# A change to a kernel

A Trainium2 kernel in raw Bass. Each change is traced through the code before it is run; then its result is given, and at the end why.

## The inputs

From the reference program:

~~~python
kernel_name = 'mk_macaron_d1_jaxref_r8_71fec9'
~~~

The reference program's inputs, by name, type and shape:

~~~text
L0_attn_x: float32 [4, 1024, 128]
L0_attn_norm1_scale: float32 [128]
L0_attn_norm2_scale: float32 [128]
L0_attn_Wq: float32 [128, 128]
L0_attn_bq: float32 [128]
L0_attn_Wk: float32 [128, 128]
L0_attn_bk: float32 [128]
L0_attn_Wv: float32 [128, 128]
L0_attn_bv: float32 [128]
L0_attn_Wg: float32 [128, 128]
L0_attn_bg: float32 [128]
L0_attn_Wo: float32 [128, 128]
L0_attn_bo: float32 [128]
L0_attn_router_W: float32 [128, 8]
L0_attn_router_b: float32 [8]
L0_attn_W1: float32 [8, 128, 512]
L0_attn_b1: float32 [8, 512]
L0_attn_W2: float32 [8, 512, 128]
L0_attn_b2: float32 [8, 128]
L0_ffn_router_w: float32 [16, 128]
L0_ffn_gate_up_w: float32 [16, 128, 256]
L0_ffn_down_w: float32 [16, 128, 128]
L0_ffn_shared_gate_w: float32 [256, 128]
L0_ffn_shared_up_w: float32 [256, 128]
L0_ffn_shared_down_w: float32 [128, 256]
~~~

## The kernel

This version passes the check below. Parts that the changes do not touch are left out, as marked.

~~~python
from contextlib import ExitStack
import numpy as np
import concourse.bass as bass
from concourse import mybir
P = 128
D = 128
BATCH = 4
SEQ_TILES = 8
TILES = BATCH * SEQ_TILES
TOKENS = TILES * P
LN_EPS = 1e-5
FFN_EXPERTS = 16
FFN_HID = 128
SHARED = 256
FFN_TILES = 2 * TOKENS // P + FFN_EXPERTS - 1
PAIRS = (FFN_TILES + 1) // 2
MOE_EXPERTS = 8
MOE_HID = 512
HID_CHUNKS = MOE_HID // P
CAPACITY = int(1.25 * (TOKENS / MOE_EXPERTS))
CAP_TILES = CAPACITY // P
MOE_TILES = MOE_EXPERTS * CAP_TILES
MOE_ROWS = MOE_TILES * P
assert CAP_TILES * P == CAPACITY
# ... lines 25 to 31 stand in the diff
DEN_EPS = 1e-6
F32 = mybir.dt.float32
BF16 = mybir.dt.bfloat16
F16 = mybir.dt.float16
I32 = mybir.dt.int32
ALU = mybir.AluOpType
ACT = mybir.ActivationFunctionType
AX = mybir.AxisListType.X
# ... lines 40 to 46 stand in the diff
for _name, _width in CONST_WIDTHS.items():
    CONST_AT[_name] = (_at, _at + _width)
    _at += _width
CONST_COLS = _at
CONST_FIRST = CONST_AT["restart"][0]
ID_SHIFT = TOKENS // 2
FAR = float(2 ** 20)
def constants():
    p = np.arange(P)
    c = {}
    c["ident"] = np.eye(P)
    c["headmask"] = (p[:, None] // DK == np.arange(D)[None] // DK)
    c["headcol"] = (p[:, None] // DK == np.arange(HEADS)[None])
    c["ones"] = np.ones((P, FFN_EXPERTS))
    c["rev"] = np.tile(FFN_EXPERTS - np.arange(FFN_EXPERTS), (P, 1))
# ... lines 62 to 67 stand in the diff
    angle = (np.arange(SEQ_TILES * P, dtype=np.float32)[:, None] * inv[None]).astype(np.float32)
    cos = np.cos(angle).reshape(SEQ_TILES, P, half).transpose(1, 0, 2)
    sin = np.sin(angle).reshape(SEQ_TILES, P, half).transpose(1, 0, 2)
    c["cos"] = np.concatenate([cos, cos], -1).reshape(P, -1)
    c["sin"] = np.concatenate([sin, -sin], -1).reshape(P, -1)
    c["minus_half"] = np.full((P, BATCH), -0.5)
    return np.concatenate([c[n].astype(np.float32) for n in CONST_WIDTHS], axis=1)
def constants16():
    p = np.arange(P)
    return np.concatenate([-1.0 * (p[:, None] >= p[None]), np.tile(p, (P, 1))], axis=1).astype(np.float16)
class Core:
    pass
class Linked:
    def __init__(self, eng, done):
        self.eng, self.done, self.n = eng, done, 0
    def __call__(self, ins):
        self.n += 1
        ins.then_inc(self.done, 1)
        self.eng.wait_ge(self.done, self.n)
class Scope:
    sems = []
    def __init__(self, nc, tag):
        self.nc, self.tag, self.stack = nc, tag, ExitStack()
# ... lines 91 to 94 left out
    def sb(self, name, shape, dt=F32):
        return self.stack.enter_context(self.nc.sbuf_tensor(f"{self.tag}_{name}", shape, dt))
    def ps(self, name, shape=(P, 512), dt=F32):
        return self.stack.enter_context(self.nc.psum_tensor(f"{self.tag}_{name}", list(shape), dt))
    def sem(self, name):
        Scope.sems.append(self.nc.alloc_semaphore(f"{self.tag}_{name}"))
        return Scope.sems[-1]
# ... lines 102 to 150 left out
        last = nc.vector.bn_stats(stats[:, b, :], x[:, b, :])
    link(last)
    for b in range(BATCH):
        last = nc.vector.bn_aggr(mean_var[:, b, :], stats[:, b, :])
    last.then_inc(ready, 1)
def top_two(nc, link, values, rev, one_hots, tops, scratch):
    same, first = scratch
# ... lines 158 to 163 left out
    for k in range(2):
        link(nc.vector.tensor_reduce(tops[k], values, axis=AX, op=ALU.max))
        link(nc.vector.tensor_tensor(same, values, by_row(tops[k]), ALU.is_equal))
        link(nc.vector.tensor_tensor(same, same, rank, ALU.mult))
        link(nc.vector.tensor_reduce(first, same, axis=AX, op=ALU.max))
        link(nc.vector.tensor_tensor(one_hots[k], rank, by_row(first), ALU.is_equal))
        if k == 0:
            link(nc.vector.scalar_tensor_tensor(values, one_hots[0], -1e30, values, ALU.mult, ALU.add))
class Returned:
    def __init__(self, s, rows, back_slot, gates):
        self.rows, self.back_slot, self.gates = rows, back_slot, gates
        self.got = [s.sb(f"back{k}", [P, 2, BATCH, D]) for k in range(2)]
        self.arrived = [s.sem(f"back_arrived{k}") for k in range(2)]
        self.started = 0
        self.used, self.half = s.sem("back_used"), s.sem("back_half")
    def gather_until(self, pool, count):
        for n in range(self.started, min(count, 2 * BATCH * SEQ_TILES)):
            j, (k, b) = n // (2 * BATCH), divmod(n % (2 * BATCH), BATCH)
            if j >= 2 and k == b == 0:
                pool.wait_ge(self.used, j - 1)
            t = SEQ_TILES * b + j
            pool.indirect_dma_start(
                out=self.got[j % 2][:, k, b, :], out_offset=None, in_=self.rows,
                in_offset=bass.IndirectOffsetOnAxis(ap=self.back_slot[:, k, t:t + 1], axis=0),
            ).then_inc(self.arrived[j % 2], 16)
        self.started = max(self.started, count)
    def add(self, nc, vec, x, j):
        vec.wait_ge(self.arrived[j % 2], 16 * 2 * BATCH * (j // 2 + 1))
        for k, done in enumerate((self.half, self.used)):
            for b in range(BATCH):
                t = SEQ_TILES * b + j
                last = nc.vector.scalar_tensor_tensor(
# ... lines 196 to 201 stand in the diff
            last = nc.tensor.matmul(down_ps[:, b * D:(b + 1) * D], hid[:, h, b * P:(b + 1) * P],
                                    core.shared_down[:, h, :], start=(h == 0), stop=(h == 1))
    return last
def ffn_front(nc, core, tag, combine=None, load=None):
    shared_steps = 0 if combine else SEQ_TILES - LATE
    lead = 1 if combine else 2
    choices_after = {2: (0, 2), 4: (2, 5), 6: (5, 7), 7: (7, 8)} if combine else {1: (0, 2), 3: (2, 4), 7: (4, 8)}
    with Scope(nc, tag) as s, nc.Block() as block:
# ... lines 210 to 218 left out
        same = s.sb("same", [P, BATCH, SEQ_TILES, FFN_EXPERTS])
        first = s.sb("first", [P, BATCH, SEQ_TILES])
        t_ps = [s.ps(f"t{k}") for k in range(2)]
        logits_ps, down_ps = s.ps("logits_ps"), s.ps("down_ps")
        gate_ps = [s.ps(f"gate_ps{k}") for k in range(2)]
        up_ps = [s.ps(f"up_ps{k}") for k in range(2)]
        stats_ready, rstd_ready, pool_step, vec_step = (s.sem(n) for n in ("stats_ready", "rstd_ready", "pool_step", "vec_step"))
        norm_ready, turned, turn_copied, logits_done, logits_read = (
            s.sem(n) for n in ("norm_ready", "turned", "turn_copied", "logits_done", "logits_read"))
# ... lines 228 to 240 stand in the diff
                sp.wait_ge(stored[k], 16 * (SEQ_TILES // 2))
        @block.gpsimd
        def _(pool):
# ... lines 244 to 252 stand in the diff
                    pool.wait_ge(norm_ready, j - 1)
                pool.tensor_tensor(rstd[j % 2][:], var_eps[:], core.c("minus_half"), ALU.pow).then_inc(rstd_ready, 1)
        @block.scalar
        def _(act):
            def copy_turned(j):
# ... lines 258 to 277 left out
        @block.vector
        def _(vec):
            link = Linked(vec, vec_step)
            vec.wait_ge(core.const_loaded, 16)
            def hidden(i, h):
# ... lines 283 to 286 left out
                nc.vector.tensor_tensor(hid[i % 2][:, h, :], gate[:, h, :], up_ps[h][:], ALU.mult).then_inc(hid_ready, 1)
# ... lines 288 to 299 left out
            def normalise(j):
                vec.wait_ge(rstd_ready, j + 1)
                if j >= 2:
                    vec.wait_ge(turned, j - 1)
                    vec.wait_ge(stored[j % 2], 16 * (j // 2))
# ... lines 305 to 332 left out
        def _(pe):
# ... lines 334 to 378 left out
def rank(nc, core, tag, pick, experts, tiles, capacity=None, load=None, late=()):
    cells = experts * TILES
    choices = 2 * TILES
    per_group = 8
    groups = choices // per_group
    pool_groups, act_groups = (1, 3, 6), (0, 2, 4, 5, 7)
    with Scope(nc, tag) as s, nc.Block() as block:
        both = s.sb("both", [P, experts, TILES], F16)
        upto = s.sb("upto", [P, experts, TILES])
        place = s.sb("place", [P, experts, TILES])
        work = s.sb("work", [P, experts, TILES])
        used_tiles, ends, base = (s.sb(n, [P, experts]) for n in ("used_tiles", "ends", "base"))
        rounded = s.sb("rounded", [P, experts], I32)
        picked = [s.sb(f"picked{k}", [P, TILES, experts]) for k in range(2)]
# ... lines 393 to 399 stand in the diff
        distance = [s.sb(f"distance{k}", [P, per_group, tiles], F16) for k in range(2)]
        minus_hi = s.sb("minus_hi", [P, choices])
# ... lines 402 to 407 stand in the diff
            up_ps, down_ps = [s.ps(f"up_ps{k}") for k in range(2)], s.ps("down_ps")
            up_done, hid_ready, down_done, x_updated = (s.sem(n) for n in ("up_done", "hid_ready", "down_done", "x_updated"))
        both_ready, counted, vec_step, hi_ready, lo_ready, hot_used, tokens_done = (
            s.sem(n) for n in ("both_ready", "counted", "vec_step", "hi_ready", "lo_ready", "hot_used", "tokens_done"))
        minus_hi_ready, act_step, act_hi_hot, pool_hi_hot = (s.sem(n) for n in ("minus_hi_ready", "act_step", "act_hi_hot", "pool_hi_hot"))
        whose_ready, whose_turned, tanh_done = (s.sem(n) for n in ("whose_ready", "whose_turned", "tanh_done"))
        by_expert = lambda ap: ap.rearrange("p t e -> p e t")
        flat = lambda ap: ap.rearrange("p e t -> p (e t)")
        @block.sync
        def _(sp):
            if load:
                load(sp)
        @block.scalar
        def _(act):
            if capacity is None:
                nc.scalar.activation(tanh[:], core.tops[:], ACT.Tanh, scale=0.5).then_inc(tanh_done, 1)
            act.wait_ge(core.rank_loaded, 16 * 2)
            act.wait_ge(minus_hi_ready, 1)
            for a, g in enumerate(act_groups):
                if a >= 2:
                    act.wait_ge(act_hi_hot, a - 1)
                for u in range(per_group):
                    n = g * per_group + u
                    last = nc.scalar.activation(distance[a % 2][:, u, :], core.const16[:, P:P + tiles], ACT.Abs, bias=minus_hi[:, n:n + 1])
                last.then_inc(act_step, 1)
                act.wait_ge(act_step, a + 1)
                nc.scalar.activation(hi_hot[g][:], distance[a % 2][:], ACT.Relu, scale=-1.0, bias=1.0).then_inc(act_hi_hot, 1)
        @block.gpsimd
        def _(pool):
            pool.wait_ge(place_ready, 1)
            pool.tensor_tensor(picked[1][:], pick[1], place[:].rearrange("p e t -> p t e"), ALU.mult).then_inc(pool_picked, 1)
            pool.wait_ge(hi_ready, 1)
            pool.wait_ge(core.rank_loaded, 16 * 2)
            for g in pool_groups:
                for u in range(per_group):
                    n = g * per_group + u
                    last = pool.tensor_scalar(hi_hot[g][:, u, :], core.const16[:, P:P + tiles], hi[:, n:n + 1], None, ALU.is_equal)
                last.then_inc(pool_hi_hot, 1)
        @block.vector
        def _(vec):
            link = Linked(vec, vec_step)
            def hidden(n):
                vec.wait_ge(up_done, n + 1)
                nc.vector.tensor_tensor(hid[:, n, :], core.late_gate[:, n, :], up_ps[n % 2][:], ALU.mult).then_inc(hid_ready, 1)
# ... lines 452 to 461 left out
            nc.vector.tensor_tensor(both[:], by_expert(pick[0]), by_expert(pick[1]), ALU.add).then_inc(both_ready, 1)
# ... lines 463 to 470 left out
            if capacity is None:
# ... lines 472 to 476 left out
                nc.vector.scalar_tensor_tensor(place[:], spread(base[:], TILES), float(P), place[:], ALU.mult, ALU.add).then_inc(place_ready, 1)
                vec.wait_ge(place_ready, 1)
                nc.vector.tensor_scalar(base[0:tiles, :], ends[0:tiles, :], core.c("part")[0:tiles, :], None,
                                        ALU.is_le, ALU.add, accum_out=whose[0:tiles, :]).then_inc(whose_ready, 1)
            else:
                link(nc.vector.tensor_scalar(work[:], place[:], float(capacity), FAR, ALU.is_ge, ALU.mult))
                link(nc.vector.tensor_tensor(place[:], place[:], work[:], ALU.add))
                nc.vector.tensor_tensor(place[:], place[:], spread(core.c("expert_base"), TILES), ALU.add).then_inc(place_ready, 1)
                vec.wait_ge(place_ready, 1)
            nc.vector.tensor_tensor(picked[0][:], pick[0], place[:].rearrange("p e t -> p t e"), ALU.mult).then_inc(picked_ready, 1)
            vec.wait_ge(picked_ready, 1)
            nc.vector.tensor_reduce(slot[:, 0, :], picked[0][:], axis=AX, op=ALU.add)
            vec.wait_ge(pool_picked, 1)
            link(nc.vector.tensor_reduce(slot[:, 1, :], picked[1][:], axis=AX, op=ALU.add))
            slots = slot[:].rearrange("p k t -> p (k t)")
# ... lines 492 to 494 left out
            nc.vector.tensor_copy(hi[:], hi_int[:]).then_inc(hi_ready, 1)
            nc.vector.tensor_scalar(minus_hi[:], hi_int[:], -1.0, None, ALU.mult).then_inc(minus_hi_ready, 1)
            link(nc.vector.tensor_copy(lo[:], lo_int[:]))
            for g in range(groups):
                if g >= 2:
                    vec.wait_ge(hot_used, g - 1)
                for u in range(per_group):
# ... lines 502 to 508 stand in the diff
                if 0 <= g - 3 and (g - 3) % 2 == 0 and (g - 3) // 2 < len(late):
                    update_x((g - 3) // 2)
            if capacity is None:
# ... lines 512 to 522 stand in the diff
                j, h = halves[n]
                if n >= 2:
                    pe.wait_ge(hid_ready, n - 1)
                nc.tensor.matmul(up_ps[n % 2][:], core.shared_up[:, h * P:(h + 1) * P], core.norm_t[:, j, :],
                                 start=True, stop=True).then_inc(up_done, 1)
# ... lines 528 to 531 left out
            if capacity is None:
                pe.wait_ge(whose_ready, 1)
                nc.tensor.matmul(whose_ps[0:1, 0:tiles], whose[0:tiles, :], core.c("ident")[0:tiles, 0:tiles],
# ... lines 535 to 537 left out
                up_of(1)
            for g in range(groups):
                pe.wait_ge(lo_ready, g + 1)
                for of, ready in ((pool_groups, pool_hi_hot), (act_groups, act_hi_hot)):
                    if g in of:
# ... lines 543 to 550 stand in the diff
                if g % 2 == 1 and g < 2 * len(late):
                    pe.wait_ge(hid_ready, g + 1)
                    if g >= 3:
                        pe.wait_ge(x_updated, g // 2)
                    shared_down_of(nc, core, hid[:, g - 1:g + 1, :], down_ps).then_inc(down_done, 1)
def ffn_experts(nc, core, tag, prepare=False):
    ring = 4
    width = lambda pair: min(2, FFN_TILES - 2 * pair)
    with Scope(nc, tag) as s, nc.Block() as block:
        rows = [s.sb(f"rows{k}", [P, 2, D]) for k in range(ring)]
# ... lines 561 to 565 left out
        t_ps = [s.ps(f"t_ps{k}") for k in range(2)]
        gu_ps = [s.ps(f"gu_ps{k}", [P, 2, 2 * FFN_HID]) for k in range(2)]
        ht_ps = [s.ps(f"ht_ps{k}") for k in range(2)]
        out_ps = [s.ps(f"out_ps{k}") for k in range(2)]
        arrived = [s.sem(f"arrived{k}") for k in range(ring)]
        stored = [s.sem(f"stored{k}") for k in range(2)]
        turned, turn_copied, gu_done, silu_done, hid_ready = (
            s.sem(n) for n in ("turned", "turn_copied", "gu_done", "silu_done", "hid_ready"))
        hid_turned, hid_copied, out_done, out_copied = (
            s.sem(n) for n in ("hid_turned", "hid_copied", "out_done", "out_copied"))
        stores = core.ffn_out_rows.rearrange("(a p) d -> p a d", p=P)
        if prepare:
            rest = s.sb("rest", [1, BIAS_COLS])
            bias_parts = s.sb("bias_parts", [1, 3, BIAS_COLS], BF16)
            split_step, bias_split, bias_stored = s.sem("split_step"), s.sem("bias_split"), s.sem("bias_stored")
        @block.gpsimd
        def _(pool):
            for i in range(PAIRS):
                if i >= ring:
                    pool.wait_ge(turned, i - ring + 1)
                for h in range(width(i)):
                    tile = 2 * i + h
                    pool.indirect_dma_start(
                        out=rows[i % ring][:, h, :], out_offset=None, in_=core.norm_rows,
                        in_offset=bass.IndirectOffsetOnAxis(ap=core.gather_id[:, tile:tile + 1], axis=0),
                    ).then_inc(arrived[i % ring], 16)
        @block.tensor
        def _(pe):
            expert = {}
            pe.wait_ge(core.experts_loaded, 16 * 2)
            for i in range(PAIRS + 3):
                if i < PAIRS:
                    pe.wait_ge(arrived[i % ring], 32 * (i // ring) + 16 * width(i))
# ... lines 599 to 618 left out
                if 0 <= q < PAIRS:
                    pe.wait_ge(hid_copied, q + 1)
                    if q >= 2:
                        pe.wait_ge(out_copied, q - 1)
# ... lines 623 to 627 left out
        def _(act):
            for i in range(PAIRS + 3):
                if i < PAIRS:
                    act.wait_ge(turned, i + 1)
                    if i >= 2:
                        act.wait_ge(gu_done, i - 1)
                    nc.scalar.activation(rows_t[i % 2][:, 0:width(i) * P], t_ps[i % 2][:, 0:width(i) * P], ACT.Copy).then_inc(turn_copied, 1)
                q = i - 1
                if 0 <= q < PAIRS:
                    act.wait_ge(gu_done, q + 1)
                    if q >= 2:
                        act.wait_ge(hid_ready, q - 1)
                    nc.scalar.activation(gate[q % 2][:, 0:width(q), :], gu_ps[q % 2][:, 0:width(q), 0:FFN_HID], ACT.Silu).then_inc(silu_done, 1)
                q = i - 3
                if 0 <= q < PAIRS:
                    act.wait_ge(out_done, q + 1)
                    if q >= 2:
                        act.wait_ge(stored[q % 2], 16 * (q // 2))
                    nc.scalar.activation(out[q % 2][:, 0:width(q), :], out_ps[q % 2][:, 0:width(q) * P].rearrange("p (h d) -> p h d", d=D),
                                         ACT.Copy).then_inc(out_copied, 1)
        @block.vector
        def _(vec):
# ... lines 650 to 657 left out
            for i in range(PAIRS + 2):
                q = i - 1
                if 0 <= q < PAIRS:
# ... lines 661 to 663 left out
                    nc.vector.tensor_tensor(hid[q % 2][:, 0:width(q), :], gate[q % 2][:, 0:width(q), :],
                                            gu_ps[q % 2][:, 0:width(q), FFN_HID:], ALU.mult).then_inc(hid_ready, 1)
# ... lines 666 to 669 left out
                        vec.wait_ge(out_done, q - 1)
                    nc.vector.tensor_copy(hid_t[q % 2][:, 0:width(q) * P], ht_ps[q % 2][:, 0:width(q) * P]).then_inc(hid_copied, 1)
        @block.sync
        def _(sp):
            if prepare:
# ... lines 675 to 682 stand in the diff
            for k in range(2):
                sp.wait_ge(stored[k], 16 * (PAIRS // 2))
class Ring:
    def __init__(self, s, name, plan):
        self.banks = [s.ps(f"{name}{k}") for k in range(2)]
        self.filled = [s.sem(f"{name}_filled{k}") for k in range(2)]
        self.emptied = [s.sem(f"{name}_emptied{k}") for k in range(2)]
        self.at = {use: divmod(n, 2) for n, use in enumerate(plan)}
# ... lines 691 to 706 left out
def attention(nc, core, tag, combine):
    S = SEQ_TILES
# ... lines 709 to 716 left out
    with Scope(nc, tag) as s, nc.Block() as block:
        back = Returned(s, *combine)
# ... lines 719 to 745 left out
        same = s.sb("same", [P, BATCH, S, MOE_EXPERTS])
# ... lines 747 to 750 left out
        ring = Ring(s, "ring", plan())
# ... lines 752 to 758 left out
        sig = {n: s.sem(n) for n in names}
        r2_stored = [s.sem(f"r2_stored{k}") for k in range(2)]
        rows = core.moe_rows.rearrange("(b j p) d -> j p b d", p=P, j=S)
# ... lines 762 to 765 left out
        def _(sp):
            for j in range(S):
                sp.wait_ge(sig["r2_ready"], j + 1)
                sp.dma_start(rows[j], r2[j % 2][:]).then_inc(r2_stored[j % 2], 16)
            for k in range(2):
                sp.wait_ge(r2_stored[k], 16 * (S // 2))
        @block.gpsimd
        def _(pool):
            link = Linked(pool, sig["pool_step"])
            half = core.c("minus_half")
            for i in range(first, end):
                j = i - 3
                if within(j):
# ... lines 779 to 782 left out
                    pool.tensor_tensor(rms2[:], mean_sq2[:], half, ALU.pow).then_inc(sig["rms2_ready"], 1)
                j = i + 2
                if within(j):
# ... lines 786 to 793 left out
                    pool.tensor_tensor(offset[j % 2][:], neg_mean[:], rms1[j % 2][:], ALU.mult).then_inc(sig["rms1_ready"], 1)
# ... lines 795 to 800 left out
        def _(act):
# ... lines 802 to 881 left out
        def _(vec):
# ... lines 883 to 889 left out
            def rotary(i, q):
# ... lines 891 to 896 left out
                nc.vector.tensor_tensor(two(sin_part), by_head, sin_of(i), ALU.mult).then_inc(sig["qk_read"], 1)
# ... lines 898 to 994 left out
        def _(pe):
# ... lines 996 to 1026 left out
            def project(j, q, bank, at, done, read):
# ... lines 1028 to 1036 left out
                last.then_inc(done, 1)
# ... lines 1038 to 1041 left out
            for i in range(first, end):
# ... lines 1043 to 1072 left out
                if within(i - 3):
                    ring.await_emptied(pe, "r2_t", i - 3)
                    ring.claim(pe, "logits", i - 3)
                    for b in range(BATCH):
                        last = nc.tensor.matmul(ring.bank("logits", i - 3)[:, b * MOE_EXPERTS:(b + 1) * MOE_EXPERTS],
# ... lines 1078 to 1087 left out
def moe_experts(nc, core, tag):
    half = CAPACITY // 2
    assert MOE_EXPERTS == SEQ_TILES
    split = 3
    parts = ((0, split), (split, CAP_TILES))
    with Scope(nc, tag) as s, nc.Block() as block:
        rows = [s.sb(f"rows{k}", [P, CAP_TILES, D]) for k in range(2)]
        rows_t = [s.sb(f"rows_t{k}", [P, CAPACITY]) for k in range(2)]
        hid = [s.sb(f"hid{k}", [P, HID_CHUNKS, CAPACITY]) for k in range(2)]
        out = [s.sb(f"out{k}", [P, CAP_TILES, D]) for k in range(2)]
        t_ps = [s.ps(f"t_ps{k}") for k in range(2)]
        hid_ps = [s.ps(f"hid_ps{k}") for k in range(4)]
        out_ps = [s.ps(f"out_ps{k}") for k in range(2)]
        arrived = [[s.sem(f"arrived{k}_{part}") for part in range(2)] for k in range(2)]
# ... lines 1102 to 1113 stand in the diff
                    n = e * CAP_TILES + t
                    pool.indirect_dma_start(
# ... lines 1116 to 1121 stand in the diff
                for k, (lo, hi) in enumerate(parts):
                    pe.wait_ge(arrived[e % 2][k], 16 * (hi - lo) * (e // 2 + 1))
                    if e >= 1:
                        pe.wait_ge(turn_copied, 2 * (e - 1) + k + 1)
                    for t in range(lo, hi):
                        last = nc.tensor.transpose(t_ps[k][:, (t - lo) * P:(t - lo + 1) * P], rows[e % 2][:, t, :], core.c("ident"))
                    last.then_inc(turned, 1)
            pe.wait_ge(core.moe_loaded, 16 * (1 + 2 * MOE_EXPERTS))
            turn(0)
            for e in range(MOE_EXPERTS):
                for u, (c, h) in enumerate(units):
# ... lines 1133 to 1136 left out
                    nc.tensor.matmul(hid_ps[n % 4][:, 0:half], core.w1[:, e, c * P:(c + 1) * P],
                                     rows_t[e % 2][:, h * half:(h + 1) * half], start=True, stop=True).then_inc(hid_done, 1)
                if e + 1 < MOE_EXPERTS:
                    turn(e + 1)
                pe.wait_ge(gelu_done, len(units) * (e + 1))
                for k, (lo, hi) in enumerate(parts):
                    if e >= 1:
                        pe.wait_ge(out_copied, 2 * (e - 1) + k + 1)
                    for t in range(lo, hi):
                        dst = out_ps[k][:, (t - lo) * D:(t - lo + 1) * D]
# ... lines 1147 to 1151 left out
        @block.scalar
        def _(act):
            act.wait_ge(core.moe_loaded, 16 * (1 + 2 * MOE_EXPERTS))
            for e in range(MOE_EXPERTS):
                for u, (c, h) in enumerate(units):
                    n = len(units) * e + u
                    act.wait_ge(hid_done, n + 1)
                    if u == 0 and e >= 2:
                        act.wait_ge(out_done, 2 * (e - 1))
                    bias = e * HID_CHUNKS + c
                    nc.scalar.activation(hid[e % 2][:, c, h * half:(h + 1) * half], hid_ps[n % 4][:, 0:half], ACT.Gelu,
                                         bias=core.b1[:, bias:bias + 1]).then_inc(gelu_done, 1)
        @block.vector
        def _(vec):
            def copy_turned(e):
                for k, (lo, hi) in enumerate(parts):
                    vec.wait_ge(turned, 2 * e + k + 1)
                    if e >= 2 and k == 0:
                        vec.wait_ge(hid_done, len(units) * (e - 1))
                    nc.vector.tensor_scalar(rows_t[e % 2][:, lo * P:hi * P], t_ps[k][:, 0:(hi - lo) * P], core.norm2[:], None, ALU.mult
                                            ).then_inc(turn_copied, 1)
            copy_turned(0)
            for e in range(MOE_EXPERTS):
                nc.vector.tensor_tensor(core.x[:, :, e, :], core.x[:, :, e, :], core.a1[:, :, e, :], ALU.add)
                if e + 1 < MOE_EXPERTS:
                    copy_turned(e + 1)
# ... lines 1178 to 1193 stand in the diff
        back = Returned(s, *combine)
        gate = s.sb("gate", [P, 2, BATCH * P])
        hid = [s.sb(f"hid{k}", [P, 2, BATCH * P]) for k in range(2)]
        gate_ps = [s.ps(f"gate_ps{k}") for k in range(2)]
        up_ps = [s.ps(f"up_ps{k}") for k in range(2)]
        down_ps = [s.ps(f"down_ps{k}") for k in range(2)]
        gate_done, up_done, silu_done, hid_ready, down_done, shared_added = (
            s.sem(n) for n in ("gate_done", "up_done", "silu_done", "hid_ready", "down_done", "shared_added"))
        out_stored = core.out_stored
        @block.gpsimd
        def _(pool):
            back.gather_until(pool, 2 * BATCH * SEQ_TILES)
        @block.scalar
        def _(act):
            for j in range(SEQ_TILES):
                for h in range(2):
                    act.wait_ge(gate_done, 2 * j + h + 1)
                    if j >= 1:
                        act.wait_ge(hid_ready, 2 * (j - 1) + h + 1)
                    nc.scalar.activation(gate[:, h, :], gate_ps[h][:], ACT.Silu).then_inc(silu_done, 1)
        @block.vector
        def _(vec):
            def hidden(j):
                for h in range(2):
                    vec.wait_ge(silu_done, 2 * j + h + 1)
                    vec.wait_ge(up_done, 2 * j + h + 1)
                    if h == 0 and j >= 2:
                        vec.wait_ge(down_done, j - 1)
                    nc.vector.tensor_tensor(hid[j % 2][:, h, :], gate[:, h, :], up_ps[h][:], ALU.mult).then_inc(hid_ready, 1)
            hidden(0)
            for j in range(SEQ_TILES):
                if j + 1 < SEQ_TILES:
                    hidden(j + 1)
                xj = core.x[:, :, j, :]
                vec.wait_ge(down_done, j + 1)
                nc.vector.scalar_tensor_tensor(
                    xj, down_ps[j % 2][:].rearrange("p (b d) -> p b d", d=D), 0.5, xj, ALU.mult, ALU.add
                ).then_inc(shared_added, 1)
                vec.wait_ge(shared_added, j + 1)
                back.add(nc, vec, xj, j)
        @block.tensor
        def _(pe):
            for i in range(SEQ_TILES + 1):
                for h in range(2 if i < SEQ_TILES else 0):
                    if i >= 1:
                        pe.wait_ge(silu_done, 2 * (i - 1) + h + 1)
                    nc.tensor.matmul(gate_ps[h][:], core.shared_gate[:, h * P:(h + 1) * P], core.norm_t[:, i, :],
                                     start=True, stop=True).then_inc(gate_done, 1)
                    if i >= 1:
                        pe.wait_ge(hid_ready, 2 * (i - 1) + h + 1)
                    nc.tensor.matmul(up_ps[h][:], core.shared_up[:, h * P:(h + 1) * P], core.norm_t[:, i, :],
                                     start=True, stop=True).then_inc(up_done, 1)
                q = i - 1
                if q >= 0:
                    pe.wait_ge(hid_ready, 2 * q + 2)
                    if q >= 2:
                        pe.wait_ge(shared_added, q - 1)
                    shared_down_of(nc, core, hid[q % 2], down_ps[q % 2]).then_inc(down_done, 1)
        @block.sync
        def _(sp):
            for j in range(SEQ_TILES):
                sp.wait_ge(back.used, j + 1)
                sp.dma_start(out_steps[j], core.x[:, :, j, :]).then_inc(out_stored, 16)
            sp.wait_ge(out_stored, 16 * SEQ_TILES)
def allocate(nc, stack):
    core = Core()
    def sb(name, shape, dt=F32):
        return stack.enter_context(nc.sbuf_tensor(f"core_{name}", shape, dt))
    core.x = sb("x", [P, BATCH, SEQ_TILES, D])
    core.a1 = sb("a1", [P, BATCH, SEQ_TILES, D])
    core.norm_t = core.a1[:].rearrange("p b j d -> p (b j d)").rearrange("p (j n) -> p j n", j=SEQ_TILES)
    core.const = sb("const", [P, CONST_COLS])
    core.gate_up = sb("gate_up", [P, FFN_EXPERTS, 2 * FFN_HID])
    core.down = sb("down", [P, FFN_EXPERTS, D])
    core.ffn_router = sb("ffn_router", [P, FFN_EXPERTS])
    core.shared_gate = sb("shared_gate", [P, SHARED])
    core.shared_up = sb("shared_up", [P, SHARED])
    core.shared_down = sb("shared_down", [P, 2, D])
    core.qkvg = sb("qkvg", [P, 4, D])
    core.wo = sb("wo", [P, D])
    core.norm1 = sb("norm1", [P, 1])
    core.norm2 = sb("norm2", [P, 1])
    core.moe_router = sb("moe_router", [P, MOE_EXPERTS])
    core.router_bias = sb("router_bias", [P, MOE_EXPERTS])
    core.b1 = sb("b1", [P, MOE_EXPERTS * HID_CHUNKS])
    core.w1 = sb("w1", [P, MOE_EXPERTS, MOE_HID])
    core.w2 = sb("w2", [P, MOE_EXPERTS, HID_CHUNKS, D])
    core.bias_row = sb("bias_row", [1, BIAS_COLS])
    core.bias3 = sb("bias3", [3, BIAS_COLS], BF16)
    core.const16 = sb("const16", [P, 2 * P], F16)
    core.zero = sb("zero", [P, D])
    core.ones16 = sb("ones16", [P, P], F16)
    core.ones_bf = sb("ones_bf", [3, P], BF16)
    core.pick_all = stack.enter_context(nc.sbuf_tensor("core_pick", [P, 2, TILES * FFN_EXPERTS], F32))
    core.late_gate = sb("late_gate", [P, 2 * LATE, BATCH * P])
    core.tops = sb("tops", [P, 2, TILES])
    core.logits = sb("logits", [P, TILES, MOE_EXPERTS])
    core.gates = sb("gates", [P, 2, TILES])
# ... lines 1292 to 1297 stand in the diff
    core.c = lambda name: core.const[:, CONST_AT[name][0]:CONST_AT[name][1]]
# ... lines 1299 to 1305 stand in the diff
    core.x_loaded = [sem(f"x_loaded{j}") for j in range(SEQ_TILES)]
    core.const_loaded, core.shared_loaded, core.rank_loaded = sem("const_loaded"), sem("shared_loaded"), sem("rank_loaded")
    core.experts_loaded, core.bias_loaded = sem("experts_loaded"), sem("bias_loaded")
    core.attention_loaded, core.moe_loaded = sem("attention_loaded"), sem("moe_loaded")
    core.out_stored = sem("out_stored")
def build(nc, w, x, out):
    Scope.sems = []
    with ExitStack() as stack:
# ... lines 1314 to 1320 stand in the diff
        ffn_experts(nc, core, "ffn1", prepare=True)
        free_semaphores(nc)
        attention(nc, core, "attn", ffn_back)
        rank(nc, core, "rank2", core.moe_pick, MOE_EXPERTS, MOE_TILES, CAPACITY)
        moe_experts(nc, core, "moe")
        ffn_front(nc, core, "front3", moe_back)
# ... lines 1327 to 1336 left out
def host_arrays(inputs):
    arrays = {"x": np.ascontiguousarray(inputs["L0_attn_x"]), "const": constants(), "const16": constants16()}
    for name, given in PLAIN.items():
        arrays[name] = np.ascontiguousarray(inputs[f"L0_attn_{given}"])
    b1 = arrays["b1"].reshape(MOE_EXPERTS * HID_CHUNKS, P)
    arrays["b1"] = np.ascontiguousarray(b1.T)
    for name, given in FFN_PLAIN.items():
        arrays[name] = np.ascontiguousarray(inputs[f"L0_ffn_{given}"])
    for name, given in FFN_TURNED.items():
        arrays[name] = np.ascontiguousarray(np.asarray(inputs[f"L0_ffn_{given}"]).T)
    return arrays
def kernel(**inputs):
# ... lines 1349 to 1357 left out
    got = run_bass_kernel_spmd(nc, [{f"in_{name}": a for name, a in arrays.items()}], core_ids=[0])
    return got.results[0]["result"]
~~~

## The check

Each version is built for the chip and then run in the instruction-level simulator with its race detector on. The run must end, and the outputs must be finite and agree with the reference within bounds. A version can fail by a data race, a semaphore race, a deadlock, NaN or inf, wrong values, a read of memory that it has not written, or a refusal by the build. The simulator fills memory that was never written with NaN and refuses most reads of bytes that still belong to an earlier tile.

## Change 1, to the kernel above

~~~diff
--- before.py
+++ after.py
@@ -25,7 +25,6 @@
 HEADS = 16
 DK = D // HEADS
 CHUNK = 64
-FRONT_AHEAD = 6
 LATE = 2
 ATTENTION_AHEAD = (3, 5, 5, 7, 8, 8, 8, 8)
 BIAS_COLS = 5 * D + MOE_EXPERTS * D
@@ -40,7 +39,7 @@
 CONST_WIDTHS = dict(
     ident=P, rev=FFN_EXPERTS, minus_half=BATCH,
     restart=FFN_EXPERTS * TILES, token_id=TILES, part=1, ones=FFN_EXPERTS,
-    expert_base=MOE_EXPERTS, headmask=D, headcol=HEADS, cos=SEQ_TILES * DK, sin=SEQ_TILES * DK,
+    expert_base=MOE_EXPERTS, token_code=TILES, empty_row=MOE_TILES, headmask=D, headcol=HEADS, cos=SEQ_TILES * DK, sin=SEQ_TILES * DK,
 )
 CONST_AT = {}
 _at = 0
@@ -62,6 +61,9 @@
     c["restart"] = np.tile((np.arange(FFN_EXPERTS * TILES) % TILES) != 0, (P, 1))
     c["token_id"] = P * np.arange(TILES)[None] + p[:, None] - ID_SHIFT
     c["part"] = p[:, None]
+    token = P * np.arange(TILES)[None] + p[:, None]
+    c["token_code"] = token - ID_SHIFT + (token >= ID_SHIFT)
+    c["empty_row"] = 2 * TOKENS + P * np.arange(MOE_TILES)[None] + p[:, None] - ID_SHIFT
     c["expert_base"] = np.tile(CAPACITY * np.arange(MOE_EXPERTS), (P, 1))
     half = DK // 2
     inv = (1.0 / 10000.0 ** (np.arange(half, dtype=np.float32) / half)).astype(np.float32)
@@ -196,6 +198,27 @@
                     x[:, b, :], self.got[j % 2][:, k, b, :], self.gates[:, k, t:t + 1], x[:, b, :], ALU.mult, ALU.add)
             last.then_inc(done, 1)
             vec.wait_ge(done, j + 1)
+class PairRows:
+    def __init__(self, s, rows, gates, depth):
+        self.steps = rows[0:2 * TOKENS, :].rearrange("(k b j p) d -> j p (k b) d", p=P, j=SEQ_TILES, k=2)
+        self.gates, self.depth = gates, depth
+        self.got = [s.sb(f"pair{k}", [P, 2, BATCH, D]) for k in range(depth)]
+        self.arrived = [s.sem(f"pair_arrived{k}") for k in range(depth)]
+        self.used, self.half = s.sem("pair_used"), s.sem("pair_half")
+    def load(self, sp, j):
+        if j >= self.depth:
+            sp.wait_ge(self.used, j - self.depth + 1)
+        sp.dma_start(self.got[j % self.depth][:].rearrange("p k b d -> p (k b) d"), self.steps[j]
+                     ).then_inc(self.arrived[j % self.depth], 16)
+    def add(self, nc, vec, x, j):
+        vec.wait_ge(self.arrived[j % self.depth], 16 * (j // self.depth + 1))
+        for k, done in enumerate((self.half, self.used)):
+            for b in range(BATCH):
+                t = SEQ_TILES * b + j
+                last = nc.vector.scalar_tensor_tensor(
+                    x[:, b, :], self.got[j % self.depth][:, k, b, :], self.gates[:, k, t:t + 1], x[:, b, :], ALU.mult, ALU.add)
+            last.then_inc(done, 1)
+            vec.wait_ge(done, j + 1)
 def shared_down_of(nc, core, hid, down_ps):
     for b in range(BATCH):
         for h in range(2):
@@ -228,13 +251,18 @@
         gate_done, up_done, silu_done, hid_ready, down_done, x_updated = (
             s.sem(n) for n in ("gate_done", "up_done", "silu_done", "hid_ready", "down_done", "x_updated"))
         stored = [s.sem(f"stored{k}") for k in range(2)]
-        back = Returned(s, *combine) if combine else None
+        back = PairRows(s, *combine, depth=4) if combine else None
         rows = core.norm_rows.rearrange("(b j p) d -> j p b d", p=P, j=SEQ_TILES)
         @block.sync
         def _(sp):
             if load:
                 load(sp)
+            if back:
+                for j in range(back.depth):
+                    back.load(sp, j)
             for j in range(SEQ_TILES):
+                if back and 1 <= j <= SEQ_TILES - back.depth:
+                    back.load(sp, j + back.depth - 1)
                 sp.wait_ge(norm_ready, j + 1)
                 sp.dma_start(rows[j], norm[j % 2][:]).then_inc(stored[j % 2], 16)
             for k in range(2):
@@ -244,9 +272,6 @@
             link = Linked(pool, pool_step)
             pool.wait_ge(core.const_loaded, 16)
             for j in range(SEQ_TILES):
-                if back:
-                    ahead = FRONT_AHEAD if j < SEQ_TILES - 2 else 2 * BATCH
-                    back.gather_until(pool, 2 * BATCH * (j + 1) + ahead)
                 pool.wait_ge(stats_ready, j + 1)
                 link(pool.tensor_scalar(var_eps[:], mean_var[j % 2][:, :, 1], LN_EPS, None, ALU.add))
                 if j >= 2:
@@ -393,7 +418,7 @@
         place_ready, picked_ready, pool_picked = s.sem("place_ready"), s.sem("picked_ready"), s.sem("pool_picked")
         slot = s.sb("slot", [P, 2, TILES])
         slot_int, hi_int, lo_int = (s.sb(n, [P, choices], I32) for n in ("slot_int", "hi_int", "lo_int"))
-        clamped = s.sb("clamped", [P, 2, TILES])
+        second, taken, beyond, target = (s.sb(n, [P, tiles]) for n in ("second", "taken", "beyond", "target"))
         hi, lo = s.sb("hi", [P, choices]), s.sb("lo", [P, choices])
         lo_hot = [s.sb(f"lo_hot{k}", [P, per_group, P], F16) for k in range(2)]
         hi_hot = [s.sb(f"hi_hot{g}", [P, per_group, tiles], F16) for g in range(groups)]
@@ -402,6 +427,8 @@
         whose = s.sb("whose", [P, 1])
         tanh = s.sb("tanh", [P, 2, TILES])
         behind_ps, total_ps, token_ps, whose_ps = (s.ps(n) for n in ("behind_ps", "total_ps", "token_ps", "whose_ps"))
+        second_ps = s.ps("second_ps") if capacity else None
+        code = core.c("token_code" if capacity else "token_id")
         if late:
             halves = [(j, h) for j in late for h in range(2)]
             hid = s.sb("hid", [P, len(halves), BATCH * P])
@@ -502,7 +529,7 @@
                     n = g * per_group + u
                     last = nc.vector.tensor_scalar(
                         lo_hot[g % 2][:, u, :], core.const16[:, P:], lo[:, n:n + 1],
-                        core.c("token_id")[:, n % TILES:n % TILES + 1], ALU.is_equal, ALU.mult)
+                        code[:, n % TILES:n % TILES + 1], ALU.is_equal, ALU.mult)
                 last.then_inc(lo_ready, 1)
                 if g < 2 * len(late):
                     hidden(g)
@@ -512,11 +539,19 @@
                 nc.vector.tensor_copy(core.back_slot[:], slot[:])
                 vec.wait_ge(whose_turned, 1)
                 nc.vector.tensor_scalar(core.expert_ids[:], whose_ps[0:1, 0:tiles], float(experts - 1), None, ALU.min)
+            vec.wait_ge(tokens_done, 1)
+            if capacity is None:
+                nc.vector.tensor_scalar(core.gather_id[:, 0:tiles], token_ps[:, 0:tiles], float(ID_SHIFT), None, ALU.add)
             else:
-                link(nc.vector.tensor_scalar(clamped[:], slot[:], float(experts * capacity), None, ALU.min))
-                nc.vector.tensor_copy(core.back_slot[:], clamped[:])
-            vec.wait_ge(tokens_done, 1)
-            nc.vector.tensor_scalar(core.gather_id[:, 0:tiles], token_ps[:, 0:tiles], float(ID_SHIFT), None, ALU.add)
+                link(nc.vector.tensor_copy(second[:], second_ps[:, 0:tiles]))
+                link(nc.vector.tensor_tensor(taken[:], second[:], token_ps[:, 0:tiles], ALU.add))
+                link(nc.vector.tensor_scalar(beyond[:], taken[:], 0.0, -1.0, ALU.is_gt, ALU.mult))
+                link(nc.vector.scalar_tensor_tensor(target[:], taken[:], float(ID_SHIFT), beyond[:], ALU.add, ALU.add))
+                nc.vector.tensor_copy(core.gather_id[:, 0:tiles], target[:])
+                nc.vector.tensor_scalar(second[:], second[:], 0.0, float(TOKENS), ALU.not_equal, ALU.mult)
+                link(nc.vector.scalar_tensor_tensor(taken[:], taken[:], 0.0, core.c("empty_row"), ALU.is_equal, ALU.mult))
+                link(nc.vector.tensor_tensor(target[:], target[:], second[:], ALU.add))
+                nc.vector.tensor_tensor(core.scatter_id[:, 0:tiles], target[:], taken[:], ALU.add)
         @block.tensor
         def _(pe):
             def up_of(n):
@@ -543,8 +578,10 @@
                         pe.wait_ge(ready, of.index(g) + 1)
                 for u in range(per_group):
                     n = g * per_group + u
-                    last = nc.tensor.matmul(token_ps[:, 0:tiles], lo_hot[g % 2][:, u, :], hi_hot[g][:, u, :],
-                                            start=(n == 0), stop=(n == choices - 1))
+                    of_second = capacity is not None and n >= TILES
+                    last = nc.tensor.matmul((second_ps if of_second else token_ps)[:, 0:tiles], lo_hot[g % 2][:, u, :], hi_hot[g][:, u, :],
+                                            start=(n == 0 or (of_second and n == TILES)),
+                                            stop=(n == choices - 1 or (capacity is not None and n == TILES - 1)))
                 last.then_inc(tokens_done if g == groups - 1 else hot_used, 1)
                 if g + 2 < 2 * len(late):
                     up_of(g + 2)
@@ -675,8 +712,10 @@
                 sp.wait_ge(bias_split, 1)
                 for k in range(3):
                     sp.dma_start(core.bias3[k:k + 1, :], bias_parts[:, k, :]).then_inc(bias_stored, 16)
-                sp.dma_start(core.moe_out_rows[MOE_ROWS:MOE_ROWS + P, :], core.zero[:]).then_inc(bias_stored, 16)
-                sp.wait_ge(bias_stored, 16 * 4)
+                for k in range(4):
+                    sp.dma_start(core.moe_pairs[k * TOKENS // 2:(k + 1) * TOKENS // 2, :].rearrange("(a p) d -> p a d", p=P),
+                                 core.zero[:].unsqueeze(1).to_broadcast([P, TILES // 2, D])).then_inc(bias_stored, 16)
+                sp.wait_ge(bias_stored, 16 * 7)
             for q in range(PAIRS):
                 sp.wait_ge(out_copied, q + 1)
                 sp.dma_start(stores[:, 2 * q:2 * q + width(q), :], out[q % 2][:, 0:width(q), :]).then_inc(stored[q % 2], 16)
@@ -1102,12 +1141,11 @@
         stored = [s.sem(f"stored{k}") for k in range(2)]
         turned, turn_copied, hid_done, gelu_done, out_done, out_copied = (
             s.sem(n) for n in ("turned", "turn_copied", "hid_done", "gelu_done", "out_done", "out_copied"))
-        stores = core.moe_out_rows[0:MOE_ROWS, :].rearrange("(e t p) d -> e p t d", p=P, t=CAP_TILES)
         units = [(c, h) for h in range(2) for c in range(HID_CHUNKS)]
         assert half <= split * P
         @block.gpsimd
         def _(pool):
-            for e in range(MOE_EXPERTS):
+            def gather(e):
                 if e >= 2:
                     pool.wait_ge(turned, 2 * (e - 1))
                 for t in range(CAP_TILES):
@@ -1116,6 +1154,23 @@
                         out=rows[e % 2][:, t, :], out_offset=None, in_=core.moe_rows,
                         in_offset=bass.IndirectOffsetOnAxis(ap=core.gather_id[:, n:n + 1], axis=0),
                     ).then_inc(arrived[e % 2][int(t >= split)], 16)
+            def scatter(e):
+                for k, (lo, hi) in enumerate(parts):
+                    pool.wait_ge(out_copied, 2 * e + k + 1)
+                    for t in range(lo, hi):
+                        n = e * CAP_TILES + t
+                        pool.indirect_dma_start(
+                            out=core.moe_pairs, out_offset=bass.IndirectOffsetOnAxis(ap=core.scatter_id[:, n:n + 1], axis=0),
+                            in_=out[e % 2][:, t, :], in_offset=None,
+                        ).then_inc(stored[e % 2], 16)
+            gather(0)
+            gather(1)
+            for e in range(MOE_EXPERTS):
+                if e + 2 < MOE_EXPERTS:
+                    gather(e + 2)
+                scatter(e)
+            for k in range(2):
+                pool.wait_ge(stored[k], 16 * CAP_TILES * (MOE_EXPERTS // 2))
         @block.tensor
         def _(pe):
             def turn(e):
@@ -1178,16 +1233,9 @@
                 for k, (lo, hi) in enumerate(parts):
                     vec.wait_ge(out_done, 2 * e + k + 1)
                     if k == 0 and e >= 2:
-                        vec.wait_ge(stored[e % 2], 16 * (e // 2))
+                        vec.wait_ge(stored[e % 2], 16 * CAP_TILES * (e // 2))
                     nc.vector.tensor_copy(out[e % 2][:, lo:hi, :], out_ps[k][:, 0:(hi - lo) * D].rearrange("p (t d) -> p t d", d=D)
                                           ).then_inc(out_copied, 1)
-        @block.sync
-        def _(sp):
-            for e in range(MOE_EXPERTS):
-                sp.wait_ge(out_copied, 2 * e + 2)
-                sp.dma_start(stores[e], out[e % 2][:]).then_inc(stored[e % 2], 16)
-            for k in range(2):
-                sp.wait_ge(stored[k], 16 * (MOE_EXPERTS // 2))
 def ffn_last(nc, core, tag, combine, out):
     out_steps = out.rearrange("b (j p) d -> j p b d", p=P)
     with Scope(nc, tag) as s, nc.Block() as block:
@@ -1292,6 +1340,7 @@
     core.moe_gates = sb("moe_gates", [P, 2, TILES])
     core.back_slot = sb("back_slot", [P, 2, TILES], I32)
     core.gather_id = sb("gather_id", [P, 2 * PAIRS], I32)
+    core.scatter_id = sb("scatter_id", [P, MOE_TILES], I32)
     core.expert_ids = sb("expert_ids", [1, 2 * PAIRS], I32)
     core.pick = [core.pick_all[:, k, :].rearrange("p (t e) -> p t e", e=FFN_EXPERTS) for k in range(2)]
     core.moe_pick = [core.pick_all[:, k, 0:TILES * MOE_EXPERTS].rearrange("p (t e) -> p t e", e=MOE_EXPERTS) for k in range(2)]
@@ -1299,7 +1348,7 @@
     core.norm_rows = nc.dram_tensor("norm_rows", [TOKENS, D], F32, kind="Internal").ap()
     core.ffn_out_rows = nc.dram_tensor("ffn_out_rows", [FFN_TILES * P, D], F32, kind="Internal").ap()
     core.moe_rows = nc.dram_tensor("moe_rows", [TOKENS, D], F32, kind="Internal").ap()
-    core.moe_out_rows = nc.dram_tensor("moe_out_rows", [MOE_ROWS + P, D], F32, kind="Internal").ap()
+    core.moe_pairs = nc.dram_tensor("moe_pairs", [2 * TOKENS + MOE_ROWS, D], F32, kind="Internal").ap()
     return core
 def add_semaphores(nc, core, stack):
     sem = lambda name: stack.enter_context(nc.semaphore(f"core_{name}"))
@@ -1314,7 +1363,7 @@
         core = allocate(nc, stack)
         add_semaphores(nc, core, stack)
         ffn_back = (core.ffn_out_rows, core.back_slot, core.gates)
-        moe_back = (core.moe_out_rows, core.back_slot, core.moe_gates)
+        moe_back = (core.moe_pairs, core.moe_gates)
         ffn_front(nc, core, "front1", load=lambda sp: load_first(sp, core, w, x))
         rank(nc, core, "rank1", core.pick, FFN_EXPERTS, 2 * PAIRS, load=lambda sp: load_rest(sp, core, w),
              late=range(SEQ_TILES - LATE, SEQ_TILES))
~~~

### Trace

1. Hunks in order:
 - `FRONT_AHEAD` is removed.
 - `CONST_WIDTHS` gains `token_code` (32 columns) and `empty_row` (40); `constants()` fills both.
 - New class `PairRows`: `depth` SBUF tiles, `pair_arrived{k}`, `pair_used`, `pair_half`.
 - `ffn_front`: `back` becomes `PairRows(depth=4)`; loads move to the sync queue; the pool gathers go.
 - `rank`: `clamped` is replaced by `second, taken, beyond, target`; new bank `second_ps` when `capacity` is given; `code` replaces `token_id`; tail arithmetic writes `gather_id` and `scatter_id`; second-choice matmuls go to `second_ps`.
 - `ffn_experts`: four zero stores to `moe_pairs`, `bias_stored` wait 16 * 7.
 - `moe_experts`: pool gathers and scatters; the sync block goes; the `stored` target is scaled by `CAP_TILES`.
 - `allocate`/`build`: `scatter_id`, `moe_pairs` of 2 * 4096 + 5120 = 13312 rows, `moe_back` of two members.

2. Constants. TOKENS = 4096, CAPACITY = 640, CAP_TILES = 5, MOE_TILES = 40, ID_SHIFT = 2048. `token - ID_SHIFT + (token >= ID_SHIFT)` gives -2048..-1 for the lower half and 1..2048 for the upper. Zero is never a code. Is each exact in the F16 `lo_hot`? Magnitudes reach 2048 = 2^11, where fp16 still holds every integer. The dictionary keys equal the keys of `c`, and both widths match. `token_code` and `empty_row` lie after `restart`, as `token_id` does. The constant loader is left out; `CONST_COLS` grows with the table, so a load running to the end covers them.

3. `rank2` matmuls. choices = 64, per_group = 8. n = 0 starts `token_ps`, n = 31 stops it; n = 32 starts `second_ps`, n = 63 stops it. Could the second start clear the first group's bits? The Trainium skill's PSUM page limits the clear to the output's own bank, and `second_ps` is a separate [P, 512] fp32 allocation. Banks: behind, total, token, whose, second = 5 in `rank2`. Where `late` adds three, `capacity` is None and the total is 7. With `capacity` None, `of_second` is False and the flags stay start at 0, stop at 63. `tokens_done` rises on the last matmul of g = 7, after every write to both banks.

4. Tail arithmetic, traced by value.
 - Token 0 as first choice: `token_ps` = -2048, second 0, `taken` = -2048, `beyond` = -0, target 0. Scatter 0.
 - Token 4095 as second choice: code 2048, `beyond` = -1, target 2048 + 2048 - 1 = 4095. Scatter 4095 + 4096 = 8191.
 - Empty slot i = 128 t + p: `taken` 0, target 2048, a readable row of `moe_rows`. `empty_row` = 8192 + i - 2048, so scatter = 8192 + i, at most 13311.
 Is every destination unique? Each (choice, token) holds at most one slot, and each empty slot has its own spare row. All 5120 rows are distinct and within 13312.

5. Hazards in that tail. `second[:]` is rewritten by an unlinked `tensor_scalar`, then read by `tensor_tensor(target, target, second)`. Between them stands `link(nc.vector.scalar_tensor_tensor(taken...))`, whose wait stops the engine until that later instruction completes; the queue is strict FIFO, and the skill's VectorE page names one intervening op as removing the stale read. The copy of `target` to `gather_id` is likewise two instructions before `target` is rewritten, behind the same wait. The final op reads `taken` and `target` after linked writes. Each instruction has at most one PSUM input: `second_ps` in the copy, `token_ps` in the add. No hazard remains.

6. Dropped choices. `slot` beyond capacity carries FAR, so its hi exceeds 39 and no `hi_hot` column matches. Its pair row then has no scatter and must hold zero. `k * TOKENS // 2` gives 0, 2048, 4096, 6144; each store covers 2048 rows as a = 16 = `TILES // 2` by 128. Rows 0..8191 are all zeroed. `core.zero` was already the source of a store at this place. The broadcast repeats only the source, which the DMA page allows. Increments: 3 + 4 = 7, and the wait is 16 * 7 before the block ends. The zero stores therefore precede all scatters.

7. `moe_experts` pool. Order: gather 0, gather 1, gather 2, scatter 0, gather 3, scatter 1, and so on. Could the scatter's wait starve the PE? gather(2) waits `turned` 2, from `turn(0)`; scatter(0) waits `out_copied` 1, 2, which need PE's e = 0 and `turn(1)`, whose gather is issued first. `turn(3)` runs at PE e = 2 and needs gather 3, which follows scatter 0 only. At e = 5, gather(7) waits `turned` 12, from `turn(5)`, already run during e = 4. scatter 6 and 7 end the loop. No cycle.

8. `out` slot reuse. At e = 2 vector waits `stored[0]` 16 * 5 * 1 = 80, which scatter(0)'s 3 + 2 DMAs produce. At e = 7 it waits `stored[1]` 240, three scatters. Scatter(e)'s increments begin only after `out_copied` for e, which follows that wait, so other increments cannot fill the count. Final wait: 16 * 5 * 4 = 320 on each, correct. The removed sync block's waits go with it.

9. Scatters in flight together are unordered among themselves, as the DMA page states. Do they touch the same DRAM bytes? By step 4 the rows are disjoint, so actual addresses do not clash. Whether the detector resolves indirect destinations per row is not printed. `scatter_id` is written in `rank2`, whose block ends before `moe`; the pool operands are SBUF and DRAM.

10. `PairRows`. Row index (k b j p): k * 4096 + b * 1024 + j * 128 + p, equal to scatter's token plus 4096 for the second choice with t = 8b + j. k's stride is four of b's, so `(k b)` merges into one step. Waits: load j = 0..3 free; at loop j = 1, load(4) waits `used` 1; at j = 4, load(7) waits `used` 4. `arrived[0]` is 16 for j = 0 and 32 for j = 4; the second load follows `used`, hence follows the first wait, so counts cannot mix.

11. Could the sync queue deadlock in `front3`? load(j + 3) at trip j waits for add(j - 1), after the prior trip waited `norm_ready` j, and normalisation of j - 1 needs that add. So the wait is already met. add(4) needs load(4), issued after `norm_ready` 1; add(7) needs load(7), issued after `norm_ready` 4. With `lead = 1` those normalisations come earlier. The vector main loop is left out, but `add(nc, vec, x, j)` keeps its signature. `stored` waits are unaffected, as store j - 2 precedes.

12. Space and other consumers. The visible core tensors total about 124 KiB; `front3` grows by 8 KiB for two more 4 KiB tiles, and `moe` holds about 36 KiB, so in these two blocks the usable 208 KiB is distant. `back_slot` is still written by `rank1`, and `Returned` still serves attention and `ffn_last`. Semaphores grow by two in `front3`; that total cannot be formed from the printed lines.

13. No fault was found. The riskiest access is the indirect scatter into `moe_pairs`: overlap is closed by the unique ids of `target` plus `second` plus `empty_row`, unwritten rows by the zero stores under `sp.wait_ge(bias_stored, 16 * 7)`, and the later read by the pool's closing `stored` waits. Residual risk is detector treatment of concurrent scatters. The forecast is a pass.

Verdict before the run: it passes the check (chance of passing: 82 in 100).

### Result

The version passed the check. It also gave the right result on a Trainium2 chip.

## Why change 1 passed

A near version failed with a data race:

~~~text
RaceCondition: Single-core race (core 0)
WRITE(moe_pairs) without proper synchronization with prior op WRITE(moe_pairs) that updates moe_stored1 to 128, but this WRITE only waited on moe_stored1 >= 80. Both are SDMA packets (numbered per (queue, engine) ring, over the whole run, in the order their producers registered them): prior is packet #190 on SWDGE queue 0 (qPoolDynamic) engine 0; current is packet #191 on SWDGE queue 0 (qPoolDynamic) engine 0: same ring (engine 0), but no packet from #190 up to (not including) #191 carries DMB or WB, and a bit on the later packet itself orders nothing before it. Remedy: DMB or WB on the earlie [cut]
[cut]
~~~

From that version to this one:

~~~diff
--- before.py
+++ after.py
@@ -40,5 +40,5 @@
     ident=P, rev=FFN_EXPERTS, minus_half=BATCH,
     restart=FFN_EXPERTS * TILES, token_id=TILES, part=1, ones=FFN_EXPERTS,
-    expert_base=MOE_EXPERTS, token_code=TILES, empty_row=1, headmask=D, headcol=HEADS, cos=SEQ_TILES * DK, sin=SEQ_TILES * DK,
+    expert_base=MOE_EXPERTS, token_code=TILES, empty_row=MOE_TILES, headmask=D, headcol=HEADS, cos=SEQ_TILES * DK, sin=SEQ_TILES * DK,
 )
 CONST_AT = {}
@@ -64,5 +64,5 @@
     token = P * np.arange(TILES)[None] + p[:, None]
     c["token_code"] = token - ID_SHIFT + (token >= ID_SHIFT)
-    c["empty_row"] = 2 * TOKENS + p[:, None] - ID_SHIFT
+    c["empty_row"] = 2 * TOKENS + P * np.arange(MOE_TILES)[None] + p[:, None] - ID_SHIFT
     c["expert_base"] = np.tile(CAPACITY * np.arange(MOE_EXPERTS), (P, 1))
     half = DK // 2
@@ -550,5 +550,5 @@
                 nc.vector.tensor_copy(core.gather_id[:, 0:tiles], target[:])
                 nc.vector.tensor_scalar(second[:], second[:], 0.0, float(TOKENS), ALU.not_equal, ALU.mult)
-                link(nc.vector.tensor_scalar(taken[:], taken[:], 0.0, core.c("empty_row")[:, 0:1], ALU.is_equal, ALU.mult))
+                link(nc.vector.scalar_tensor_tensor(taken[:], taken[:], 0.0, core.c("empty_row"), ALU.is_equal, ALU.mult))
                 link(nc.vector.tensor_tensor(target[:], target[:], second[:], ALU.add))
                 nc.vector.tensor_tensor(core.scatter_id[:, 0:tiles], target[:], taken[:], ALU.add)
@@ -1349,5 +1349,5 @@
     core.ffn_out_rows = nc.dram_tensor("ffn_out_rows", [FFN_TILES * P, D], F32, kind="Internal").ap()
     core.moe_rows = nc.dram_tensor("moe_rows", [TOKENS, D], F32, kind="Internal").ap()
-    core.moe_pairs = nc.dram_tensor("moe_pairs", [2 * TOKENS + P, D], F32, kind="Internal").ap()
+    core.moe_pairs = nc.dram_tensor("moe_pairs", [2 * TOKENS + MOE_ROWS, D], F32, kind="Internal").ap()
     return core
 def add_semaphores(nc, core, stack):
~~~

The place that could most easily break is the row for an empty slot. The five scatters of one expert are issued with no wait between any two inside a part, and between the two parts only with a wait on `out_copied`, which does not wait for the earlier scatters to land, so their destination rows must differ. Here empty slot i = 128·t + p goes to row 8192 + i, through `c["empty_row"] = 2 * TOKENS + P * np.arange(MOE_TILES)[None] + p[:, None] - ID_SHIFT` and a `moe_pairs` of `2 * TOKENS + MOE_ROWS` rows. Used slots have one row per choice and token.

The near version lacked the tile term and had only P spare rows, so empty slots on the same partition of different tiles shared row 8192 + p. Its message has a prior write that brings `moe_stored1` to 128 and a later write that waited only for 80. 128 is eight DMAs: five from e = 1 and three from e = 3. The 80 is the vector wait before `out` is reused, reached through `out_copied`. The pair is likely the scatters of t = 2 and t = 3 of e = 3.

The deciding rule is in the Trainium skill's DMA page, and the message agrees: the writes of two DMAs on the same engine and queue are not ordered. The spare rows are never read back, since `PairRows` takes `rows[0:2 * TOKENS, :]`; the near version's effect on a chip was not run.

The trace in hindsight. The forecast was right. Step 4 decided it with distinct rows up to 13311, and step 9 applied that to unordered scatters. Step 5's "two instructions before `target` is rewritten" is false: the rewrite is the third instruction after the copy; two stand between, and the wait still covers it. Step 12's "about 36 KiB" recounts to 35 KiB; its 124 KiB holds. Step 9's doubt about per-row treatment is settled: distinct rows passed, shared rows were reported. Step 6's `hi` bound, step 11's `normalise` order and step 2's constant load rest on left-out lines; the pass supports them.

To carry over. When contiguous stores become indirect scatters with no waits between them, check that every row, including the placeholder for unused slots, is distinct across all scatters in flight, because one queue does not order their writes.
